# A change to a kernel

A Trainium2 kernel in raw Bass. Each change is traced through the code before it is run; then its result is given, and at the end why.

## The inputs

From the reference program:

~~~python
kernel_name = 'mk_metaformer_d2_conv_nchw256_r4_e6bd26'
~~~

The reference program's inputs, by name, type and shape:

~~~text
x: float32 [8, 64, 32, 32]
L0_conv_Wq: float32 [128, 64]
L0_conv_bq: float32 [128]
L0_conv_Wk: float32 [16, 64]
L0_conv_bk: float32 [16]
L0_conv_Wv: float32 [16, 64]
L0_conv_bv: float32 [16]
L0_conv_Wout: float32 [64, 128]
L0_conv_bout: float32 [64]
L0_ffn_Wr: float32 [64, 8]
L0_ffn_br: float32 [8]
L0_ffn_W1: float32 [8, 64, 128]
L0_ffn_b1: float32 [8, 128]
L0_ffn_W2: float32 [8, 128, 64]
L0_ffn_b2: float32 [8, 64]
L0_ffn_gamma: float32 [64]
L0_ffn_beta: float32 [64]
L1_conv_weight: float32 [64, 64, 3, 3]
L1_ffn_gate_w: float32 [64, 8]
L1_ffn_gate_b: float32 [8]
L1_ffn_W1: float32 [8, 64, 128]
L1_ffn_b1: float32 [8, 128]
L1_ffn_W2: float32 [8, 128, 64]
L1_ffn_b2: float32 [8, 64]
~~~

## The kernel

This version passes the check below. Parts that the changes do not touch are left out, as marked.

~~~python
from contextlib import ExitStack
import numpy as np
import concourse.bass as bass
from concourse import mybir
F32 = mybir.dt.float32
F32R = mybir.dt.float32r
I32 = mybir.dt.int32
ALU = mybir.AluOpType
ACT = mybir.ActivationFunctionType
X = mybir.AxisListType.X
B, C, H, W = 8, 64, 32, 32
S = H * W
P = 128
TILES = S // P
PAIRS = B // 2
HEADS, KD = 8, 16
E, F = 8, 128
UNITS = 4 * PAIRS
UT_ = 2
HALF = S // 2
TAPS = 9
CAPACITY = float(-(-B * S * 5 // (4 * E)))
LN_C_EPS, LN_T_EPS = 1e-6, 1e-5
K_ID, K_CEN, K_IC, K_HEAD, K_REV, K_PAIR, K_HL = 0, 128, 256, 512, 520, 528, 530
# ... lines 25 to 30 left out
    def done(self, instruction):
        instruction.then_inc(self.sem, 1)
        self.n += 1
# ... lines 34 to 52 left out
    vec=(
        "a_normalise+1 b_probs f_gated9-1 b_first f_gated10-1 b_second b_weights f_gated11-1 a_sum+2 f_gated12-1 "
        "f_gated13-1 a_ss0+2 f_gated14-1 f_gated15-1 a_zn+2 b_residual+1 b_centre+1 f_gated0 f_gated1 b_ss+1 "
        "a_residual+2 f_gated2 f_gated3 b_normalise+1 f_gated4 a_centre+2 f_gated5 f_gated6 a_ss1+2 b_logits+1 "
        "f_gated7 f_gated8"
    ).split(),
# ... lines 59 to 76 left out
    vec=(
        "sum_squares2_0 normalise1_1+1 query_max3 order_rows0+2 normalise2_0 set_bo+1 order_rows1+2 query_max0+1 "
        "sum_squares2_1 query_sum3 key_max+1 normalise2_1 query_max1+1 query_sum0+1 key_norm+1 sum_squares2_2 "
        "query_sum1+1 pick_context+1 normalise2_2 block_diagonal+1 set_layer0+1 set_layer1-1 set_conv "
        "sum_squares2_3 sum_squares1_0+2 query_max2+1 normalise2_3 sum_squares1_1+2 normalise1_0+2 set_bq+2 "
        "query_sum2+1"
# ... lines 83 to 106 left out
        for par in range(2):
            period(eng.snap(2 * i + (MOST_AHEAD + par)), par, plan, parts, lambda name, b, ahead: True)
    for b in range(B - MOST_AHEAD, B + MOST_AHEAD):
        period(b, b % 2, plan, parts, image_exists)
def pair_periods(name, parts):
    parts, plan = dict(parts), ATTENTION_PLAN[name]
    assert sorted(parts) == sorted(name for name, _ in parts_of(plan))
    for p in range(-MOST_AHEAD, PAIRS + MOST_AHEAD):
        period(p, p % 2, plan, parts,
               lambda name, p, ahead: p + ahead == 0 or 0 < p + ahead < PAIRS and not name.startswith("set_"))
def largest(vec, steps, p, n, vals, rev, m, eq, rank, q, onehot):
    wide = [p, n, E]
    steps.wait()
    steps.done(vec.tensor_reduce(m, vals, X, ALU.max))
    steps.wait()
    if n == 1:
        steps.done(vec.scalar_tensor_tensor(rank, vals, m, rev.unsqueeze(1), ALU.is_equal, ALU.mult))
    else:
        steps.done(vec.tensor_tensor(eq, vals, m.unsqueeze(2).broadcast_to(wide), ALU.is_equal))
        steps.wait()
        steps.done(vec.tensor_tensor(rank, eq, rev.unsqueeze(1).broadcast_to(wide), ALU.mult))
    steps.wait()
    steps.done(vec.tensor_reduce(q, rank, X, ALU.max))
    steps.wait()
    steps.done(vec.tensor_tensor(onehot, rank, q.unsqueeze(2).broadcast_to(wide), ALU.is_equal))
def without(vec, steps, rest, first, probs):
    steps.wait()
    steps.done(vec.scalar_tensor_tensor(rest, first, -2.0, probs, ALU.mult, ALU.add))
def build(nc, x, consts, wqb, bq2, wkv, bkv, wout, bout2, wr, br, w1a, b1a, w2ta, b2ta, gammab, betab,
          wconv, wcs, gw, gbb, w1b, b1b, w2b, b2b, selb, out):
    ctx = ExitStack()
    with ctx:
        def sb(name, shape, dt=F32):
            return ctx.enter_context(nc.sbuf_tensor(name, shape, dt))
        def tiles(ap):
            return ap.rearrange("p (t c) -> p t c", c=C)
        def sem(name):
            return ctx.enter_context(nc.semaphore(name))
        K = sb("K", [P, K_N])
        ident = K[:, K_ID:K_ID + P]
        cen = K[:, K_CEN:K_CEN + P]
        ic = K[:, K_IC:K_IC + 256]
        headmask = K[:, K_HEAD:K_HEAD + HEADS]
        rev = K[:, K_REV:K_REV + E]
        pairmask = K[0:32, K_PAIR:K_PAIR + 2]
        hlmask = K[0:32, K_HL:K_HL + 2]
        ident_r = sb("ident_r", [P, P], F32R)
        ones_r = sb("ones_r", [C, P], F32R)
# ... lines 155 to 168 stand in the diff
        W1A = sb("W1A", [P, E, 2, F], F32R)
        B1A = sb("B1A", [F, E])
        HB = sb("HB", [F, 2, HALF])
        W2TA = HB[0:C, :, :].rearrange("p a (e f) -> p (a e) f", f=F)
        W2A = sb("W2A", [F, E, C])
        B2TA = sb("B2TA", [C, E])
        B2A = sb("B2A", [E, C])
        GAMMA = sb("GAMMA", [P, C])
        BETA = sb("BETA", [P, C])
        WCstage = W1stage[:, 0:5, :].rearrange("p a n -> p (a n)")[:, 0:TAPS * C].rearrange("p (t c) -> p t c", c=C)
        WC = sb("WC", [P, 3, 5, C], F32R)
        WCS = W1stage[:, 0:5, :].rearrange("p a n -> p (a n)")[:, 0:C * TAPS]
        CSCALE = sb("CSCALE", [P, 1])
        GWstage = sb("GWstage", [P, E])
        GW = sb("GW", [P, 2, E], F32R)
        GBB = sb("GBB", [P, TILES, E])
        W1B = sb("W1B", [P, E, 2, F], F32R)
        B1B = sb("B1B", [F, E])
        W2B = sb("W2B", [F, E, C])
# ... lines 188 to 196 stand in the diff
        UTR = sb("UTR", [P, B, S], F32R)
        XR = T[:, :, :, :].rearrange("p (q i) t c -> p q (i t c)", i=2)
        usum = sb("usum", [P, B, 4])
        SQ1 = sb("SQ1", [P, TILES, P])
        ss1 = sb("ss1", [P, 2 * TILES])
        var1 = sb("var1", [P, 2 * TILES])
        rstd1_ = sb("rstd1", [P, 2 * TILES])
        XNT = sb("XNT", [P, TILES, P])
        XN = sb("XN", [P, 2, S])
        KV = sb("KV", [C, S])
        nkmax = sb("nkmax", [32, 1])
        ksum = sb("ksum", [32, 1])
        rksum = sb("rksum", [32, 1])
        r01 = sb("r01", [32, 2])
        KVT = sb("KVT", [P, TILES, C])
        Z = sb("Z", [32, HEADS, KD])
        BD = sb("BD", [P, 2, HEADS, KD])
        M = sb("M", [P, 2, 2, P])
        qmax = sb("qmax", [P, 32])
        QS = sb("QS", [P, 2, 512])
        qsum = sb("qsum", [P, 32])
        rqsum = sb("rqsum", [P, 2, 32])
        QT = sb("QT", [P, 2, 4, P])
        SQ2 = sb("SQ2", [P, 2, 4, C])
        ss2 = sb("ss2", [P, 2, 4])
        var2 = sb("var2", [P, 2, 4])
        rstd2 = sb("rstd2", [P, 2, 4])
        US = sb("US", [P, 2, 4, 2, C], F32R)
        pow_half = sb("pow_half", [P, 2 * TILES])
        u8 = sb("u8", [P, E])
        R = sb("R", [E, 32, E])
        RV = sb("RV", [E, 16, 1])
        Rq = sb("Rq", [E, 2, 1])
        vals = sb("vals", [E, 4])
        D1 = KV[0:E, 0:B * C].rearrange("p (b c) -> p b c", c=C)
        D2 = sb("D2", [E, B, 4])
        wdT = sb("wdT", [E, E])
        b2row = sb("b2row", [E, C])
        WI = sb("WI", [P, B, 4])
        IDX = sb("IDX", [1, B * 2], I32)
        B2A_b = SQ2[:, :, :, :].rearrange("p k r c -> p (k r) c")
        gelu_table = sb("gelu_table", [E, 1])
        W1S = sb("W1S", [P, 2, 2, F], F32R)
        B1S = sb("B1S", [F, 2])
        W2S = sb("W2S", [F, 2, C])
        HA = XC[:, 0:2, :]
        ZA, SQA, ZN, ZG = (tiles(XN[:, k // 2, (k % 2) * HALF:(k % 2 + 1) * HALF]) for k in range(4))
        ssA = sb("ssA", [P, TILES])
        varA = sb("varA", [P, TILES])
        rstdA = sb("rstdA", [P, TILES])
        sumA = sb("sumA", [P, TILES])
        TA = sb("TA", [P, TILES, C])
        XA = XNT[:, :, 0:C]
        V = XNT[:, :, C:P]
        VS = US[:, :, :, :, :].rearrange("p k r a c -> p (k r) a c")
        VP = sb("VP", [P, 2, H + 2, W + 2], F32R)
        CV = sb("CV", [P, HALF])
        TF = QT[:, :, :, :].rearrange("p k r (h c) -> p k r h c", c=C)
        sumB = sb("sumB", [P, TILES])
        XB = SQ1[:, :, 0:C]
        SQB = SQ1[:, :, C:P]
        ssB = sb("ssB", [P, TILES])
        varB = sb("varB", [P, TILES])
        rstdB = sb("rstdB", [P, TILES])
        EN = tiles(QS[:, 0, :])
        ES = sb("ES", [P, TILES, 2, C], F32R)
        ET = sb("ET", [P, 2, S], F32R)
        G = sb("G", [P, 10, TILES, E])
# ... lines 265 to 271 stand in the diff
        ps = ctx.enter_context(nc.psum_tensor("ps", [P, 8, HALF], F32))
        s = {name: sem(name) for name in (
            "ld_const", "ld_x0", "ld_x", "ld_att", "ld_ffn0", "ld_conv", "ld_ffn1", "ld_w1b", "ld_sel", "memsets", "set_dve", "set_w2",
            "set_woc", "set_bo", "set_wocev", "set_w2ev", "set_b2ev",
            "x", "centred", "sq1", "ss1", "var1", "rstd1", "xn_tok", "xnT", "xn", "kv_ps", "kv", "kmax", "kexp",
            "rk", "kvT_ps", "kvT", "ctx", "z", "ctxT", "bd", "m_ps", "m",
            "q_ps", "qmax", "qsub", "qexp", "qsum", "rqsum", "qnorm", "qT_ps", "qT", "at_open", "att", "t_res", "sq2",
            "ss2", "var2", "rstd2", "u", "uhi", "ulo", "uT_ps", "uT",
            "router_dve", "router_pe", "router_act", "u_biased", "t_beta",
            "a_sel", "a_h", "a_gelu", "a_z_ps", "a_zc", "a_zT", "a_z", "a_sq", "a_ss", "a_var", "a_rstd", "a_zn", "a_zg", "a_t",
            "a_sum", "a_xc", "a_v", "a_vhi", "a_vlo", "a_vT", "a_img",
            "b_conv", "b_cv", "b_cvT", "b_t", "b_sum", "b_xc", "b_sq", "b_ss", "b_var", "b_rstd", "b_en", "b_ehi",
            "b_elo", "b_eT", "b_et", "b_gate", "b_lg", "b_exp", "b_top", "b_cw", "b_cwT", "b_cwt",
            "f_h", "f_gelu", "f_cw", "f_hg", "f_start", "f_w2", "f_out", "f_stored",
        )}
        block = ctx.enter_context(nc.Block())
        SA = ps[:, 0:2, :].rearrange("p a n -> p (a n)")
        Q_BANK, QT_BANK, AT_BANK, UT_BANK = (2, 3), 4, (5, 6), 7
        A_BANK, B_BANK, V_BANK, H_BANK, CW_BANK, ACC_BANK = 0, 1, 2, (3, 4), (5, 6), 7
        def image(tile, b):
            return tile[:, bass.ds(b, 1), :, :].rearrange("p a t c -> p (a t) c")
        def f32(ap):
            return ap.bitcast(F32)
        SET_BQ, SET_BO, SET_W1A, SET_SIGNS, SET_CONV, SET_W1B, SET_F1 = 3, 5, 7, 9, 11, 13, 20
        LD_ATT, LD_FFN0, LD_FFN1 = 6 * 16, 8 * 16, 5 * 16
        @block.sync
        def _(sp):
            xp = x.rearrange("(q i) c n -> q (i c) n", i=2)
            sp.dma_start(K[:, :], consts).then_inc(s["ld_const"], 16)
            sp.dma_start(XR[:, 0, :], xp[0]).then_inc(s["ld_x0"], 16)
            for dst, src in ((WKV[:, :], wkv), (BKV[:, :], bkv), (WQB[:, :], wqb), (BQ2[:, :], bq2),
                             (WOUT[:, :], wout), (BOUT2[:, :], bout2)):
                sp.dma_start(dst, src).then_inc(s["ld_att"], 16)
            sp.dma_start(XR[:, 1:PAIRS, :], xp[1:PAIRS].rearrange("q p n -> p q n")).then_inc(s["ld_x"], 16)
            for dst, src in ((WR[:, :], wr), (BR[:, :], br), (W1stage[:, :, :], w1a), (B1A[:, :], b1a),
                             (W2TA[:, :, :], w2ta), (B2TA[:, :], b2ta), (GAMMA[:, :], gammab), (BETA[:, :], betab)):
                sp.dma_start(dst, src).then_inc(s["ld_ffn0"], 16)
            for dst, src in ((GWstage[:, :], gw), (GBB[:, :, :], gbb), (B1B[:, :], b1b),
                             (W2B[:, :, :], w2b), (B2stage[:, :], b2b)):
                sp.dma_start(dst, src).then_inc(s["ld_ffn1"], 16)
            for dst, src, step, sig in ((WCstage, wconv, SET_W1A, "ld_conv"), (WCS, wcs, SET_SIGNS, "ld_conv"),
                                        (W1stage[:, :, :], w1b, SET_CONV, "ld_w1b"),
                                        (SELstage, selb, SET_W1B, "ld_sel")):
                sp.wait_ge(s["set_dve"], step)
                sp.dma_start(dst, src).then_inc(s[sig], 16)
            with sp.Fori(0, B) as b:
                sp.wait_ge(s["f_out"], b + 1)
                sp.dma_start(out[bass.ds(b, 1), :, :].rearrange("a c n -> c (a n)"), OUT).then_inc(s["f_stored"], 16)
            sp.wait_ge(s["f_stored"], 16 * B)
# ... lines 321 to 327 stand in the diff
                pool.tensor_tensor(out_, var, pow_half[:, 0:n], ALU.pow).then_inc(s[rstd_sem], 1)
            def rstd1(h):
                def part(p, par):
                    cols = slice(h * TILES, (h + 1) * TILES)
                    rstd(var1[:, cols], rstd1_[:, cols], TILES, 2 * p + h + 1, "var1", "rstd1")
                return part
            def qnorm(g):
                def part(p, par):
                    n = 4 * p + g
                    pool.wait_ge(s["rqsum"], n + 1)
                    q = QS[:, n % 2, :].rearrange("p (g d) -> p g d", d=KD)
                    pool.tensor_tensor(q, q, rqsum[:, n % 2, :].unsqueeze(2).broadcast_to([P, 32, KD]), ALU.mult)\
                        .then_inc(s["qnorm"], 1)
                return part
            def rstd2_(g):
                def part(p, par):
                    n = 4 * p + g
                    rstd(var2[:, n % 2, :], rstd2[:, n % 2, :], 4, n + 1, "var2", "rstd2")
                return part
            def ulo(g):
                def part(p, par):
                    n, k = 4 * p + g, g % 2
                    pool.wait_ge(s["uhi"], n + 1)
                    hi = f32(US[:, k, :, 0, :]).rearrange("p (j b) c -> p b j c", b=2)
                    lo = US[:, k, :, 1, :].rearrange("p (j b) c -> p b j c", b=2)
                    for i in range(2):
                        ins = pool.tensor_tensor(lo[:, i], U[:, 2 * p + i, UT_ * g:UT_ * g + UT_, :], hi[:, i],
                                                 ALU.subtract)
                    ins.then_inc(s["ulo"], 1)
                return part
            pool.wait_ge(s["memsets"], 1)
            pair_periods("pool", [(f"rstd1_{h}", rstd1(h)) for h in range(2)]
                         + [(f"{name}{g}", part(g)) for g in range(4)
                            for name, part in (("qnorm", qnorm), ("rstd2_", rstd2_), ("ulo", ulo))])
            pool.wait_ge(s["ld_ffn0"], LD_FFN0)
            pool.wait_ge(s["t_res"], UNITS)
            with pool.Fori(0, B) as b:
                pool.tensor_tensor(image(T, b), image(T, b), BETA[:, :].unsqueeze(1).broadcast_to([P, TILES, C]),
                                   ALU.add).then_inc(s["t_beta"], 1)
            pool.wait_ge(s["router_dve"], RD_B2)
            with pool.Fori(0, B) as b:
                pool.tensor_tensor(image(U, b), image(U, b),
                                   B2A_b[:, bass.ds(b, 1), :].broadcast_to([P, TILES, C]),
                                   ALU.add).then_inc(s["u_biased"], 1)
            def a_rstd(k):
                return lambda b, par: rstd(varA[:, :], rstdA[:, :], TILES, 2 * b + k + 1, "a_var", "a_rstd")
            def b_rstd(b, par):
# ... lines 375 to 378 left out
        def _(pe):
# ... lines 380 to 387 left out
                    for t in range(4 * h, 4 * h + 4):
                        ins = mm(SA[:, t * P:(t + 1) * P], XC[:, p, t * P:(t + 1) * P], cen, start=True, stop=True)
                    ins.then_inc(s["centred"], 1)
                return part
            def xn_to_channels(h):
                def part(p, par):
                    pe.wait_ge(s["xn_tok"], 2 * p + h + 1)
                    for t in range(4 * h, 4 * h + 4):
                        ins = pe.transpose(SA[:, t * P:(t + 1) * P], XNT[:, t, :], ident)
                    ins.then_inc(s["xnT"], 1)
                return part
            def keys_values(h):
                def part(p, par):
                    pe.wait_ge(s["xn"], 2 * p + h + 1)
                    if p == 0:
                        pe.wait_ge(s["ld_att"], LD_ATT)
                    mm(ps[0:C, h, :], WKV[:, :], XN[:, p % 2, h * HALF:(h + 1) * HALF], start=True, stop=True)\
                        .then_inc(s["kv_ps"], 1)
                return part
            def kv_to_tokens(p, par):
                pe.wait_ge(s["kexp"], p + 1)
                for t in range(TILES):
                    ins = pe.transpose(SA[:, t * C:(t + 1) * C], KV[:, t * P:(t + 1) * P], ident[0:C, 0:C])
                ins.then_inc(s["kvT_ps"], 1)
            def context(p, par):
                pe.wait_ge(s["kvT"], p + 1)
                for t in range(TILES):
                    ins = mm(ps[0:32, 1, 0:32], KVT[:, t, 0:32], KVT[:, t, 32:64], start=(t == 0), stop=(t == TILES - 1))
                ins.then_inc(s["ctx"], 1)
            def context_turned(p, par):
                pe.wait_ge(s["z"], 2 * (p + 1))
                mm(ps[:, 0, 0:32], Z[:, :, :].rearrange("p h e -> p (h e)"), ident[0:32, 0:32], start=True, stop=True)\
                    .then_inc(s["ctxT"], 1)
            def context_out(p, par):
                pe.wait_ge(s["bd"], p + 1)
                if p == 0:
                    pe.wait_ge(s["set_wocev"], 1)
                for i in range(2):
                    ins = mm(ps[:, 1, i * P:(i + 1) * P], BD[:, i].rearrange("p h d -> p (h d)"), WOC[:, :],
                             start=True, stop=True)
                ins.then_inc(s["m_ps"], 1)
            def queries(g):
                def part(p, par):
                    n = 4 * p + g
                    q = ps[:, Q_BANK[n % 2], :]
                    pe.wait_ge(s["xn"], 2 * p + g // 2 + 1)
# ... lines 434 to 440 stand in the diff
                    for j in range(UT_):
                        t = UT_ * g + j
                        ins = mm(q[:, j * 256:(j + 1) * 256], XN[:, p % 2, t * P:(t + 1) * P], WQB[:, :],
                                 start=False, stop=(j == UT_ - 1))
                    ins.then_inc(s["q_ps"], 1)
                return part
            def q_to_channels(g):
                def part(p, par):
                    n = 4 * p + g
                    pe.wait_ge(s["qnorm"], n + 1)
                    if n >= 1:
                        pe.wait_ge(s["qT"], n)
                    for r in range(4):
                        ins = pe.transpose(ps[:, QT_BANK, r * P:(r + 1) * P], QS[:, n % 2, r * P:(r + 1) * P], ident)
                    ins.then_inc(s["qT_ps"], 1)
                return part
            def residual(g):
                def part(p, par):
                    n = 4 * p + g
                    a = ps[:, AT_BANK[n % 2], :]
                    if n == 0:
                        pe.wait_ge(s["set_dve"], SET_BO)
                        pe.wait_ge(s["set_wocev"], 1)
                    if n >= 2:
                        pe.wait_ge(s["u"], n - 1)
                    mm(a, ones_r[:, :], BOR, start=True, stop=False, skip_group_check=True)
                    for j in range(UT_):
                        t = UT_ * g + j
                        ins = mm(a[:, j * 256:(j + 1) * 256], XC[:, p, t * P:(t + 1) * P], ic, start=False, stop=False,
                                 skip_group_check=True)
                    ins.then_inc(s["at_open"], 1)
                return part
            def attend(g):
                def part(p, par):
                    n = 4 * p + g
                    a = ps[:, AT_BANK[n % 2], :]
                    pe.wait_ge(s["m"], p + 1)
                    pe.wait_ge(s["qT"], n + 1)
                    for r in range(4):
                        ins = mm(a[:, r * P:(r + 1) * P], QT[:, n % 2, r, :], M[:, p % 2, r % 2, :],
                                 start=False, stop=(r == 3), skip_group_check=True)
                    ins.then_inc(s["att"], 1)
                return part
            def u_to_channels(g):
                def part(p, par):
                    n = 4 * p + g
# ... lines 487 to 530 left out
            def a_hidden(n):
                def part(b, par):
# ... lines 533 to 538 left out
                    for w in range(2):
                        ins = mm(ps[:, A_BANK, :], W1S[:, k, w, :],
                                 UTR[:, bass.ds(b, 1), c * HALF:(c + 1) * HALF].rearrange("p a n -> p (a n)"),
# ... lines 542 to 544 left out
            def a_output(b, par):
                pe.wait_ge(s["a_gelu"], 4 * b + 4)
                for k in range(2):
                    for c in range(2):
                        ins = mm(ps[c * C:(c + 1) * C, A_BANK, :], W2S[:, k, :], HA[:, k, c * HALF:(c + 1) * HALF],
# ... lines 550 to 565 left out
            def b_conv(k):
                def part(b, par):
# ... lines 568 to 570 left out
                    for r in range(2 * k, 2 * k + 2):
                        for dx in range(3):
                            ins = mm(ps[:, B_BANK, :],
                                     WC[:, dx, 3 - r:5 - r, :].rearrange("p k c -> p (k c)"),
                                     VP[:, par, r:r + H - 1:2, dx:dx + W], start=(r == 0 and dx == 0),
# ... lines 576 to 579 left out
            def b_to_tokens(b, par):
                pe.wait_ge(s["b_cv"], b + 1)
                for j in range(4):
                    ins = pe.transpose(ps[:, B_BANK, j * P:(j + 1) * P], CV[:, j * P:(j + 1) * P], ident)
                ins.then_inc(s["b_cvT"], 1)
            def b_to_channels(h):
                def part(b, par):
# ... lines 587 to 589 left out
                    for j in range(4):
                        ins = pe.transpose(ps[:, B_BANK, j * P:(j + 1) * P].bitcast(F32R),
# ... lines 592 to 594 left out
            def b_gates(b, par):
                pe.wait_ge(s["b_et"], 2 * (b + 1))
                for t in range(TILES):
                    ins = mm(ps[:, B_BANK, t * 2 * E:(t + 1) * 2 * E], ET[:, par, t * P:(t + 1) * P],
                             GW[:, :, :].rearrange("p k e -> p (k e)"), start=True, stop=True)
                ins.then_inc(s["b_gate"], 1)
            def b_gates_turned(h):
                def part(b, par):
# ... lines 603 to 605 left out
                    for j in range(4):
                        ins = pe.transpose(ps[0:32, B_BANK, j * P:(j + 1) * P].bitcast(F32R),
# ... lines 608 to 611 left out
            def f_hidden(m):
                e, c = m // 2, m % 2
                def part(b, par):
# ... lines 615 to 617 left out
                    for w in range(2):
                        ins = mm(ps[:, H_BANK[m % 2], :], W1B[:, e, w, :], ET[:, par, c * HALF:(c + 1) * HALF],
# ... lines 620 to 622 left out
            def f_gate(m):
                e, c = m // 2, m % 2
                def part(b, par):
                    ge(pe, s["f_hg"], 16 * b + m - 1)
                    mm(ps[:, CW_BANK[m % 2], :], SEL[:, e, :], CWT[:, par, c * HALF:(c + 1) * HALF],
                       start=True, stop=True).then_inc(s["f_cw"], 1)
                return part
            def f_start(b, par):
                ge(pe, s["f_out"], b)
                for c in range(2):
                    mm(acc, B2B[:, (1 - c) * C:(3 - c) * C], CWT[:, par, c * HALF:(c + 1) * HALF],
                       start=(c == 0), stop=False, skip_group_check=True)
                for j in range(4):
                    ins = mm(acc[:, j * P:(j + 1) * P], TF[:, par, j].rearrange("p h c -> p (h c)"), ident,
                             start=False, stop=False, skip_group_check=True)
                ins.then_inc(s["f_start"], 1)
            def f_output(e):
                def part(b, par):
                    pe.wait_ge(s["f_hg"], 16 * b + 2 * e + 2)
                    for c in range(2):
                        ins = mm(acc[c * C:(c + 1) * C, :], W2B[:, e, :], HG[:, (2 * e + c) % 4, :],
                                 start=False, stop=(e == E - 1), skip_group_check=True)
                    ins.then_inc(s["f_w2"], 1)
                return part
            pe.wait_ge(s["set_dve"], SET_F1)
            every = range(SLOTS)
            periods(pe, PLAN["pe"], dict(
                [(f"f_hidden{m}", f_hidden(m)) for m in every]
                    + [(f"a_hidden{n}", a_hidden(n)) for n in range(4)]
                    + [("a_output", a_output), ("a_z_turned", a_z_turned), ("a_vT0", a_vT(0)), ("a_vT1", a_vT(1)),
                       ("b_conv0", b_conv(0)), ("b_conv1", b_conv(1)), ("b_to_tokens", b_to_tokens), ("b_to_channels0", b_to_channels(0)),
                       ("b_to_channels1", b_to_channels(1)), ("b_gates", b_gates),
                       ("b_gates_turned0", b_gates_turned(0)), ("b_gates_turned1", b_gates_turned(1))]
                    + [(f"f_gate{m}", f_gate(m)) for m in every]
                    + [("f_start", f_start)]
                    + [(f"f_output{e}", f_output(e)) for e in range(E)]))
        @block.vector
        def _(vec):
            vr = vec.tensor_reduce
            tt = vec.tensor_tensor
            st = steps_of(vec, s["set_dve"])
            def split(hi, lo, whole):
                st.done(vec.tensor_copy(hi, whole))
                st.wait()
                st.done(tt(lo, whole, f32(hi), ALU.subtract))
            def bias_rows(rows, src):
                view = rows.rearrange("p (k n) -> p k n", n=P)
                src = src.unsqueeze(1).broadcast_to([C, 4, P])
                st.done(vec.tensor_copy(view, src))
                st.wait()
                st.done(tt(view[32:C], src[32:C], f32(view[32:C]), ALU.subtract))
            def set_bq(p, par):
# ... lines 675 to 680 stand in the diff
                vec.wait_ge(s["set_bo"], 1)
                bias_rows(BOR, ps[0:C, 7, 0:P])
                assert st.n == SET_BO
            def set_layer0(p, par):
                vec.wait_ge(s["ld_ffn0"], LD_FFN0)
                split(W1A[:, :, 0, :], W1A[:, :, 1, :], W1stage[:, :, :])
                assert st.n == SET_W1A
            def set_conv(p, par):
# ... lines 689 to 695 stand in the diff
                vec.wait_ge(s["ld_conv"], 32)
                st.done(vr(CSCALE[:, :], WCS, X, ALU.add, apply_absolute_value=True))
                st.wait()
                st.done(vec.tensor_scalar(CSCALE[:, :], CSCALE[:, :], 1.0 / (C * TAPS), None, ALU.mult))
                assert st.n == SET_CONV
            def set_layer1(p, par):
                vec.wait_ge(s["ld_w1b"], 16)
                split(W1B[:, :, 0, :], W1B[:, :, 1, :], W1stage[:, :, :])
                assert st.n == SET_W1B
                vec.wait_ge(s["ld_ffn1"], LD_FFN1)
# ... lines 706 to 718 stand in the diff
                vec.tensor_scalar(var, ss, 1.0 / C, eps, ALU.mult, ALU.add).then_inc(s[var_sem], 1)
            def order_rows(h):
                def part(p, par):
                    vec.wait_ge(s["ld_x0" if p == 0 else "ld_x"], 16)
                    vec.tensor_copy(XC[:, p, h * HALF:(h + 1) * HALF].rearrange("p (y x) -> p y x", x=W),
                                    XR[:, p, :].rearrange("p (y h x) -> p h y x", h=2, x=W)[:, h])\
                        .then_inc(s["x"], 1)
                return part
            def sum_squares1(h):
                def part(p, par):
                    vec.wait_ge(s["sq1"], 2 * p + h + 1)
                    cols = slice(h * TILES, (h + 1) * TILES)
                    vr(ss1[:, cols], SQ1[:, 4 * h:4 * h + 4, :].rearrange("p t (b c) -> p (t b) c", b=2), X, ALU.add)\
                        .then_inc(s["ss1"], 1)
                    variance(ss1[:, cols], var1[:, cols], LN_C_EPS, 2 * p + h + 1, "ss1", "var1")
                return part
            def normalise1(h):
                def part(p, par):
                    vec.wait_ge(s["rstd1"], 2 * p + h + 1)
                    tt(XNT[:, 4 * h:4 * h + 4, :].rearrange("p t (b c) -> p (t b) c", b=2), tiles(ps[:, h, :]),
                       rstd1_[:, h * TILES:(h + 1) * TILES].unsqueeze(2).broadcast_to([P, TILES, C]), ALU.mult)\
                        .then_inc(s["xn_tok"], 1)
                return part
            def key_max(p, par):
                vec.wait_ge(s["kv"], 2 * p + 2)
                vr(nkmax[:, :], KV[0:32, :], X, ALU.max, negate=True).then_inc(s["kmax"], 1)
            def key_norm(p, par):
                vec.wait_ge(s["kexp"], p + 1)
                vec.reciprocal(rksum[:, :], ksum[:, :]).then_inc(s["rk"], 1)
                vec.wait_ge(s["rk"], 2 * p + 1)
                vec.tensor_scalar(r01[:, :], pairmask, rksum[:, 0:1], None, ALU.mult).then_inc(s["rk"], 1)
            def pick_context(p, par):
                vec.wait_ge(s["ctx"], p + 1)
                vec.wait_ge(s["rk"], 2 * p + 2)
                own = [ps[0:32, 1, i * KD:(i + 1) * KD].unsqueeze(1).broadcast_to([32, HEADS, KD]) for i in range(2)]
                vec.tensor_scalar(Z[:, :, :], own[0], r01[:, 0:1], None, ALU.mult).then_inc(s["z"], 1)
                vec.wait_ge(s["z"], 2 * p + 1)
                vec.scalar_tensor_tensor(Z[:, :, :], own[1], r01[:, 1:2], Z[:, :, :], ALU.mult, ALU.add)\
                    .then_inc(s["z"], 1)
            def block_diagonal(p, par):
                vec.wait_ge(s["ctxT"], p + 1)
                for i in range(2):
                    ins = tt(BD[:, i], ps[:, 0, i * KD:(i + 1) * KD].unsqueeze(1).broadcast_to([P, HEADS, KD]),
                             headmask.unsqueeze(2).broadcast_to([P, HEADS, KD]), ALU.mult)
                ins.then_inc(s["bd"], 1)
            def query_max(g):
# ... lines 765 to 824 left out
            rd.done(vec.scalar_tensor_tensor(R[:, 0, :], ps[0:E, QT_BANK, 0:E], 1.0 / S, BR[:, :], ALU.mult, ALU.add))
# ... lines 826 to 835 left out
            rd.done(vec.tensor_scalar(R[:, 3, :], ps[0:E, QT_BANK, 0:E], float(S), CAPACITY, ALU.mult, ALU.max))
            rd.done(vec.tensor_scalar(R[:, 5, :], ps[0:E, QT_BANK, 0:E], float(S), CAPACITY, ALU.mult, ALU.is_gt))
# ... lines 838 to 927 left out
            def b_residual(b, par):
                vec.wait_ge(s["b_cvT"], b + 1)
                tt(TF[:, par], by_pairs(TA[:, :, :]), paired(ps[:, B_BANK, :]), ALU.add).then_inc(s["b_t"], 1)
# ... lines 931 to 946 left out
            def b_logits(b, par):
                vec.wait_ge(s["b_gate"], b + 1)
                steps = steps_of(vec, s["b_lg"], 4 * b)
                parts = ps[:, B_BANK, 0:TILES * 2 * E].rearrange("p (t k e) -> p k t e", k=2, e=E)
# ... lines 951 to 999 left out
        def _(act):
            av = act.activation
            def square1(h):
                def part(p, par):
                    act.wait_ge(s["centred"], 2 * p + h + 1)
                    av(SQ1[:, 4 * h:4 * h + 4, :].rearrange("p t c -> p (t c)"), ps[:, h, :], ACT.Square)\
                        .then_inc(s["sq1"], 1)
                return part
            def channels1(h):
                def part(p, par):
# ... lines 1010 to 1012 left out
                    av(XN[:, p % 2, h * HALF:(h + 1) * HALF], ps[:, h, :], ACT.Copy).then_inc(s["xn"], 1)
                return part
            def keys_values(h):
                def part(p, par):
# ... lines 1017 to 1019 left out
                    av(KV[:, h * HALF:(h + 1) * HALF], ps[0:C, h, :], ACT.Identity, bias=BKV[:, 0:1])\
                        .then_inc(s["kv"], 1)
                return part
            def key_exp(p, par):
                act.wait_ge(s["kmax"], p + 1)
                av(KV[0:32, :], KV[0:32, :], ACT.Exp, bias=nkmax[:, 0:1], accum_out=ksum[:, 0:1])\
                    .then_inc(s["kexp"], 1)
            def tokens_kv(p, par):
                act.wait_ge(s["kvT_ps"], p + 1)
                av(KVT[:, :, :].rearrange("p t c -> p (t c)"), SA[:, 0:TILES * C], ACT.Copy).then_inc(s["kvT"], 1)
            def outputs(p, par):
# ... lines 1031 to 1033 left out
                av(M[:, p % 2].rearrange("p i n -> p (i n)"), ps[:, 1, 0:2 * P], ACT.Copy).then_inc(s["m"], 1)
            def query_exp(g):
                def part(p, par):
                    n = 4 * p + g
                    act.wait_ge(s["qsub"], n + 1)
                    av(QS[:, n % 2, :], QS[:, n % 2, :], ACT.Exp).then_inc(s["qexp"], 1)
                return part
            def query_channels(g):
                def part(p, par):
# ... lines 1043 to 1046 left out
                    av(QT[:, n % 2].rearrange("p r n -> p (r n)"), ps[:, QT_BANK, :], ACT.Copy).then_inc(s["qT"], 1)
                return part
            def residual(g):
                def part(p, par):
# ... lines 1051 to 1055 left out
                    av(SQ2[:, k], ps[:, AT_BANK[k], :].rearrange("p (r x c) -> p r x c", x=2, c=C)[:, :, 1, :],
                       ACT.Square).then_inc(s["sq2"], 1)
                    for i in range(2):
                        ins = av(T[:, 2 * p + i, UT_ * g:UT_ * g + UT_, :], a[:, :, i, 0, :], ACT.Copy)
                    ins.then_inc(s["t_res"], 1)
                return part
            def u_channels(g):
                def part(p, par):
# ... lines 1064 to 1066 left out
                    for i in range(2):
                        ins = av(UTR[:, 2 * p + i, UT_ * g * P:UT_ * (g + 1) * P].rearrange("p (j n) -> p j n", n=P),
                                 src[:, :, i, :], ACT.Copy, accum_out=usum[:, 2 * p + i, g:g + 1])
                    ins.then_inc(s["uT"], 1)
                return part
            def set_outputs(p, par):
                act.wait_ge(s["set_woc"], 1)
                av(WOC[:, :], ps[:, 6, 0:P], ACT.Copy).then_inc(s["set_wocev"], 1)
# ... lines 1075 to 1081 left out
            av(W2A[:, :, :].rearrange("p e c -> p (e c)"), ps[:, Q_BANK[0], :], ACT.Copy).then_inc(s["set_w2ev"], 1)
            av(B2A[:, :], ps[0:E, Q_BANK[1], 0:C], ACT.Copy).then_inc(s["set_b2ev"], 1)
            act.wait_ge(s["router_dve"], RD_MAX1)
            av(R[:, 1, :], R[:, 0, :], ACT.Exp, bias=RV[:, 0], accum_out=RV[:, 1]).then_inc(s["router_act"], 1)
            act.wait_ge(s["router_dve"], RD_MAX2)
            av(R[:, 7, :], R[:, 6, :], ACT.Exp, bias=RV[:, 3], accum_out=RV[:, 4]).then_inc(s["router_act"], 1)
            act.wait_ge(s["router_dve"], RD_DIFF)
            av(RV[:, 8], RV[:, 10], ACT.Exp, scale=-1.0).then_inc(s["router_act"], 1)
            av(gelu_table[:, :], R[:, 1, 0:1], ACT.Gelu)
            def a_select(b, par):
                ge(act, s["a_z_ps"], b)
                for k in range(2):
                    e = act.value_load(IDX[0:1, bass.ds(2 * b + k, 1)], min_val=0, max_val=E - 1)
                    av(W1S[:, k], f32(W1A[:, bass.ds(e, 1), :, :]).rearrange("p a k f -> p (a k) f"), ACT.Copy)
                    av(B1S[:, k:k + 1], B1A[:, bass.ds(e, 1)], ACT.Copy)
                    av(W2S[:, k, :], W2A[:, bass.ds(e, 1), :].rearrange("p a c -> p (a c)"), ACT.Copy,
                       scale=WI[:, bass.ds(b, 1), k:k + 1].rearrange("p a k -> p (a k)")).then_inc(s["a_sel"], 1)
            def a_gelu(n):
                def part(b, par):
                    k, c = n // 2, n % 2
                    if n == 0:
                        act.wait_ge(s["a_sel"], 2 * (b + 1))
                    act.wait_ge(s["a_h"], 4 * b + n + 1)
                    av(HA[:, k, c * HALF:(c + 1) * HALF], ps[:, A_BANK, :], ACT.Gelu, bias=B1S[:, k:k + 1])\
                        .then_inc(s["a_gelu"], 1)
                return part
            def a_z_copy(b, par):
                act.wait_ge(s["a_z_ps"], b + 1)
                av(ZC, ps[:, A_BANK, :], ACT.Copy).then_inc(s["a_zc"], 1)
            def a_square(k):
                def part(b, par):
                    act.wait_ge(s[("a_z", "a_xc")[k]], b + 1)
                    av(SQA[:, :, :], (ZA, XA)[k][:, :, :], ACT.Square).then_inc(s["a_sq"], 1)
                return part
            def a_image(h):
                def part(b, par):
                    act.wait_ge(s["a_vT"], 2 * b + h + 1)
                    if h == 0:
                        ge(act, s["b_conv"], b - 1)
                    av(VP[:, par, h + 1:h + H:2, 1:W + 1],
                       ps[:, V_BANK, :].rearrange("p (y x) -> p y x", x=W), ACT.Copy).then_inc(s["a_img"], 1)
                return part
            def b_scale(b, par):
                act.wait_ge(s["b_conv"], b + 1)
                av(CV[:, :], ps[:, B_BANK, :], ACT.Copy, scale=CSCALE[:, 0:1]).then_inc(s["b_cv"], 1)
            def b_square(b, par):
                act.wait_ge(s["b_xc"], b + 1)
                av(SQB[:, :, :], XB[:, :, :], ACT.Square).then_inc(s["b_sq"], 1)
            def b_channels(h):
                def part(b, par):
                    act.wait_ge(s["b_eT"], 2 * b + h + 1)
                    av(ET[:, par, h * HALF:(h + 1) * HALF], ps[:, B_BANK, :], ACT.Copy).then_inc(s["b_et"], 1)
                return part
            def b_exp(b, par):
                act.wait_ge(s["b_lg"], 4 * b + 4)
                av(G[:, 1], G[:, 1], ACT.Exp).then_inc(s["b_exp"], 1)
# ... lines 1138 to 1144 stand in the diff
                def part(b, par):
                    act.wait_ge(s["f_h"], 16 * b + m + 1)
                    ge(act, s["f_hg"], 16 * b + m - 1)
                    av(HB[:, m % 2, :], ps[:, H_BANK[m % 2], :], ACT.Gelu, bias=B1B[:, m // 2:m // 2 + 1])\
                        .then_inc(s["f_gelu"], 1)
                return part
            def f_result(b, par):
                act.wait_ge(s["f_w2"], 8 * b + 8)
                ge(act, s["f_stored"], 16 * b)
                for h in range(2):
                    ins = av(OUT.rearrange("p (y h x) -> p h y x", h=2, x=W)[:, h],
                             ps[h * C:(h + 1) * C, ACC_BANK, :].rearrange("p (y x) -> p y x", x=W), ACT.Copy)
                ins.then_inc(s["f_out"], 1)
            act.wait_ge(s["set_w2ev"], 1)
            act.wait_ge(s["router_dve"], RD_IDX)
            periods(act, PLAN["act"], dict(
                [(f"f_gelu{m}", f_gelu(m)) for m in range(SLOTS)]
                    + [("f_result", f_result), ("a_z_copy", a_z_copy)]
                    + [("a_select", a_select)]
                    + [(f"a_hidden{n}", a_gelu(n)) for n in range(4)]
                    + [("a_square0", a_square(0)), ("a_square1", a_square(1)), ("a_image0", a_image(0)),
                       ("a_image1", a_image(1)), ("b_scale", b_scale),
                       ("b_square", b_square), ("b_channels0", b_channels(0)),
                       ("b_channels1", b_channels(1)), ("b_exp", b_exp),
                       ("b_gates_out0", b_gates_out(0)), ("b_gates_out1", b_gates_out(1))]))
RD_U8, RD_MAX1, RD_P1 = 1, 3, 5
RD_MAX2 = 12
RD_DIFF = RD_MAX2 + 2 + 4 + 1 + 4 + 1
RD_D2 = RD_DIFF + 5
RD_WD = RD_D2 + 2
RD_IDX = RD_WD + 2
RD_WDT = RD_IDX + 1
RD_D1 = RD_WDT + 2
RD_B2 = RD_D1 + 1
def constants():
    k = np.zeros((P, K_N), np.float32)
    eye = np.eye(C, dtype=np.float32)
    c = eye - np.float32(1.0 / C)
    k[:, K_ID:K_ID + P] = np.eye(P)
    for i in range(2):
        rows = slice(i * C, (i + 1) * C)
        k[rows, K_CEN + i * C:K_CEN + (i + 1) * C] = c
        k[rows, K_IC + i * P:K_IC + i * P + C] = eye
        k[rows, K_IC + i * P + C:K_IC + (i + 1) * P] = c
        k[i * KD:(i + 1) * KD, K_PAIR + i] = 1.0
        k[i * KD:(i + 1) * KD, K_HL + i] = 1.0
    for h in range(HEADS):
# ... lines 1192 to 1197 left out
def kernel(**inputs):
# ... lines 1199 to 1220 left out
    arrays = dict(
        x=a["x"].reshape(B, C, S), consts=k, wqb=wqb, bq2=bq2, wkv=wkv, bkv=bkv, wout=a["L0_conv_Wout"],
# ... lines 1223 to 1235 left out
    out = nc.dram_tensor("out", (B, C, S), F32, kind="ExternalOutput").ap()
# ... lines 1237 to 1239 left out
~~~

## The check

Each version is built for the chip and then run in the instruction-level simulator with its race detector on. The run must end, and the outputs must be finite and agree with the reference within bounds. A version can fail by a data race, a semaphore race, a deadlock, NaN or inf, wrong values, a read of memory that it has not written, or a refusal by the build. The simulator fills memory that was never written with NaN and refuses most reads of bytes that still belong to an earlier tile.

## Change 1, to the kernel above

~~~diff
--- before.py
+++ after.py
@@ -155,14 +155,14 @@
         ones = sb("ones", [E, P])
         WQB = sb("WQB", [P, 256])
         BQ2 = sb("BQ2", [C, P])
-        CWTB = sb("CWTB", [C, 2 * S], F32R)
-        BQR = CWTB[:, 0:512]
+        CWTB = sb("CWTB", [P, 2 * S], F32R)
+        BQR = CWTB[0:C, 0:512]
         WKV = sb("WKV", [P, C])
         BKV = sb("BKV", [C, 1])
         WOUT = sb("WOUT", [C, P])
         BOUT2 = sb("BOUT2", [C, C])
         WOC = sb("WOC", [P, P])
-        BOR = CWTB[:, 512:1024]
+        BOR = CWTB[0:C, 512:1024]
         WR = sb("WR", [P, E])
         BR = sb("BR", [E, E])
         W1stage = sb("W1stage", [P, E, F])
@@ -188,9 +188,9 @@
         B2stage = sb("B2stage", [32, C])
         B2hi = sb("B2hi", [32, C], F32R)
         B2lo = sb("B2lo", [32, C])
-        B2B = sb("B2B", [32, 3 * C], F32R)
+        B2B = sb("B2B", [P, 3 * C], F32R)
         SELstage = W1stage[0:32, :, :]
-        SEL = sb("SEL", [32, E, P], F32R)
+        SEL = sb("SEL", [P, E, P], F32R)
         XC = sb("XC", [P, PAIRS, S])
         T = sb("T", [P, B, TILES, C])
         U = sb("U", [P, B, TILES, C])
@@ -265,7 +265,7 @@
         gv = sb("gv", [P, 4, TILES])
         gq = sb("gq", [P, 2, TILES])
         CWS = sb("CWS", [P, TILES, 4, E], F32R)
-        CWT = CWTB[0:32, :].rearrange("p (k n) -> p k n", k=2)
+        CWT = CWTB[:, :].rearrange("p (k n) -> p k n", k=2)
         HG = XC[:, 2:4, :].rearrange("p a (k n) -> p (a k) n", k=2)
         ZC = QS[:, 1, :]
         OUT = W1stage[0:C, :, :].rearrange("p a n -> p (a n)")
@@ -321,7 +321,9 @@
         @block.gpsimd
         def _(pool):
             for tile, value in ((pow_half[:, :], -0.5), (ones[:, :], 1.0), (f32(ones_r[:, :]), 1.0),
-                                (f32(VP[:, :, :, :]), 0.0), (f32(B2B[:, :]), 0.0), (f32(WC[:, :, :, :]), 0.0)):
+                                (f32(CWTB[:, :]), 0.0),
+                                (f32(VP[:, :, :, :]), 0.0), (f32(B2B[:, :]), 0.0), (f32(WC[:, :, :, :]), 0.0),
+                                (f32(SEL[:, :, :]), 0.0)):
                 pool.memset(tile, value).then_inc(s["memsets"], 1)
             def rstd(var, out_, n, k, var_sem, rstd_sem):
                 pool.wait_ge(s[var_sem], k)
@@ -434,7 +436,7 @@
                     if n == 0:
                         pe.wait_ge(s["ld_att"], LD_ATT)
                         pe.wait_ge(s["set_dve"], SET_BQ)
-                        pe.wait_ge(s["memsets"], 5)
+                        pe.wait_ge(s["memsets"], 6)
                     if n >= 2:
                         pe.wait_ge(s["qsub"], n - 1)
                     mm(q, ones_r[:, :], BQR, start=True, stop=False)
@@ -675,6 +677,7 @@
                 vec.wait_ge(s["ld_const"], 16)
                 st.done(vec.tensor_copy(ident_r[:, :], ident))
                 vec.wait_ge(s["ld_att"], LD_ATT)
+                vec.wait_ge(s["memsets"], 4)
                 bias_rows(BQR, BQ2[:, :])
                 assert st.n == SET_BQ
             def set_bo(p, par):
@@ -689,7 +692,7 @@
                 vec.wait_ge(s["ld_conv"], 16)
                 st.done(vec.tensor_scalar(WCstage, WCstage, 0.0, 2.0, ALU.is_gt, ALU.mult))
                 st.wait()
-                vec.wait_ge(s["memsets"], 6)
+                vec.wait_ge(s["memsets"], 7)
                 st.done(vec.tensor_scalar(WC[:, :, 1:4, :], WCstage.rearrange("p (x y) c -> p x y c", x=3), -1.0, None,
                                           ALU.add))
                 assert st.n == SET_SIGNS
@@ -706,13 +709,14 @@
                 split(GW[:, 0, :], GW[:, 1, :], GWstage[:, :])
                 split(B2hi[:, :], B2lo[:, :], B2stage[:, :])
                 st.wait()
-                vec.wait_ge(s["memsets"], 5)
+                vec.wait_ge(s["memsets"], 6)
                 st.done(vec.tensor_scalar(B2lo[:, :], B2lo[:, :], hlmask[:, 1:2], None, ALU.mult))
                 st.wait()
-                st.done(vec.scalar_tensor_tensor(B2B[:, C:2 * C], f32(B2hi[:, :]), hlmask[:, 0:1], B2lo[:, :],
+                st.done(vec.scalar_tensor_tensor(B2B[0:32, C:2 * C], f32(B2hi[:, :]), hlmask[:, 0:1], B2lo[:, :],
                                                  ALU.mult, ALU.add))
                 vec.wait_ge(s["ld_sel"], 16)
-                st.done(vec.tensor_copy(SEL[:, :, :], SELstage))
+                vec.wait_ge(s["memsets"], 8)
+                st.done(vec.tensor_copy(SEL[0:32, :, :], SELstage))
                 assert st.n == SET_F1, st.n
             def variance(ss, var, eps, k, ss_sem, var_sem):
                 vec.wait_ge(s[ss_sem], k)
@@ -1138,7 +1142,7 @@
             def b_gates_out(h):
                 def part(b, par):
                     act.wait_ge(s["b_cwT"], 2 * b + h + 1)
-                    av(CWT[:, par, h * HALF:(h + 1) * HALF], ps[0:32, B_BANK, :], ACT.Copy)\
+                    av(CWT[0:32, par, h * HALF:(h + 1) * HALF], ps[0:32, B_BANK, :], ACT.Copy)\
                         .then_inc(s["b_cwt"], 1)
                 return part
             def f_gelu(m):
~~~

### Trace

1. Hunks in order.
   - CWTB grows from C (64) to P (128) rows. BQR and BOR become CWTB[0:C, ...] over columns 0:512 and 512:1024.
   - B2B and SEL grow from 32 to 128 rows.
   - CWT becomes all 128 rows of CWTB, viewed as [P, 2, 1024].
   - The GpSimd memset list gains CWTB in fourth place and SEL in last place.
   - PE `queries`, n == 0: the `memsets` wait goes 5 to 6.
   - Vector `set_bq`: new wait `memsets` 4.
   - Vector `set_conv`: wait 6 to 7.
   - Vector `set_layer1`: wait 5 to 6, output B2B[0:32, C:2C], a new wait of 8, and output SEL[0:32].
   - ACT `b_gates_out`: destination becomes CWT[0:32, par, ...].

2. Memset counts. The old order was pow_half 1, ones 2, ones_r 3, VP 4, B2B 5, WC 6. The new order is pow_half 1, ones 2, ones_r 3, CWTB 4, VP 5, B2B 6, WC 7, SEL 8. The waits compare as follows: `set_bq` needs CWTB and waits for 4; `set_conv` writes WC and waits for 7; the B2B write waits for 6; the SEL copy waits for 8; PE waits for 6, which covers ones, ones_r, CWTB, VP and B2B. Pool's own `pool.wait_ge(s["memsets"], 1)` wants pow_half, still number 1. Every printed wait names the right memset.

3. Can one count be met by different increments? Every printed increment of `memsets` comes from the one Pool loop. The Trainium skill (TensorE and PSUM pages) gives the GpSimd queue as strict FIFO, per Q7, and the GPSIMD page has an instruction complete only when all eight cores have signalled. Each core takes memset k before k+1, so the completion of k+1 on all cores implies the completion of k on all. A value of 6 therefore cannot arrive with CWTB unfinished. The memsets write disjoint tensors, so the warning about reading another core's partitions does not arise among them.

4. Do the new waits close a cycle? The eight memsets precede every Pool wait and have no condition of their own. Vector at `memsets` 4 and 8, and PE at 6, therefore wait only for work that always completes. The `set_dve` count is not altered: `st.done` calls are the same in number, so SET_BQ = 3, SET_BO = 5, SET_CONV = 11, SET_W1B = 13 and SET_F1 = 20 hold. From 13: two GW steps, two B2 steps, the B2lo multiply, the B2B write and the SEL copy give 20. The SP queue's waits at 7, 9, 11 and 13 are still met.

5. Is BQR cleared by the new memset after it is filled? `vec.wait_ge(s["memsets"], 4)` stands before `bias_rows(BQR, ...)`, so CWTB is zero first. BOR is filled in `set_bo`, whose assertion needs st.n = 5 following the 3 of `set_bq`; the plan has `set_bq+2` and `set_bo+1`, so `set_bq` runs one period earlier on the same queue. BOR therefore comes after the wait as well. Each view keeps [64, 512], and `rows.rearrange("p (k n) -> p k n", n=P)` gives [64, 4, 128], matching `broadcast_to([C, 4, P])`. `mm(q, ones_r[:, :], BQR, ...)` still contracts 64 rows on both sides.

6. The gate product: `mm(ps[:, CW_BANK[m % 2], :], SEL[:, e, :], CWT[:, par, c * HALF:(c + 1) * HALF])`. The stationary operand is now [128, 128] and the moving one [128, 512], so the contraction of 128 agrees and the output is one bank of 512 fp32. What do the extra rows hold?
   - SEL rows 32:128 hold zero from memset 8; rows 0:32 come from SELstage, [32, 8, 128], into [32, 8, 128].
   - CWT par 0 is columns 0:1024. Rows 32:63 hold the low parts of the bias rows, src minus the rounded src; rows 64:127 hold zero.
   - CWT par 1 is columns 1024:2048. Rows 32:127 hold zero from memset 4.

   Are the leftover bias values harmful? They are differences of loaded or computed biases, finite, and meet zero weights. The sum gains only zeros. No row is unwritten, so the NaN filling is not met.

7. The same question for `f_start`: `mm(acc, B2B[:, (1 - c) * C:(3 - c) * C], CWT[:, par, ...])`. For c = 0 the columns are 64:192, for c = 1 they are 0:128. B2B was zeroed over all 128 rows and 192 columns; only [0:32, 64:128] is rewritten. Rows 32:127 are zero in both slices, and the leftover bias values again multiply zero. B2hi and B2lo have 32 rows, matching the 32-row output. `hlmask` also has 32 rows, so that Vector instruction's inputs and output agree and start at partition 0.

8. Who orders the new reads on PE? PE waits for SET_F1 = 20 before the last periods. The twentieth step is the SEL copy, which Vector issues after seeing `memsets` 8. PE's own wait of 6 in `queries` covers CWTB and B2B directly. Rows 32:63 of BQR and BOR were written by Vector by steps 3 and 5, also below 20. All new rows are written once before any gate product and never again, because ACT's destination is `CWT[0:32, par, ...]`.

9. ACT writes of rows 0:32, traced. At b = 0, par = 0, h = 0 it writes columns 0:512, where BQR stood. PE's BQR and BOR reads come before `b_gates_turned`, on the same queue; ACT waits for `b_cwT`, which comes after them. MATMULs complete in program order by the Trainium skill's TensorE page, so this is ordered. At b = 2 it rewrites par 0, read by f_gate at b = 0. The row range ACT writes is the old one and PE reads those rows in the same instructions, so that ordering is unaltered. At b = 7 it writes par 1 likewise. The source `ps[0:32, B_BANK, :]` has 32 rows, so the destination had to be cut to 32, and it is. ACT's first write over memset data also follows: `b_cwT` comes from PE after its `memsets` wait.

10. Other users of renumbered memsets. ACT's VP writes in `a_image` wait for `a_vT`, from PE after its wait of 6, and VP is now 5. PE's WC reads follow SET_F1, and Vector had waited for 7. Does `residual` at n = 0 need its own wait for ones_r? It lacks one in the printed code, but its `set_dve` wait of SET_BO implies Vector passed `memsets` 4, and ones_r is 3. Lines left out could hold a further wait on `memsets`; nothing printed depends on one.

11. Space and legality. The note on allocation says a tile with fewer partitions still reserves its bytes on all 128, so CWTB stays 8192 bytes, SEL 4096 and B2B 768 per partition. Growth is zero. The added memsets are SBUF writes by GpSimd through `f32(...)`, the form used for ones_r, VP, B2B and WC. A contraction of 128 rows fits the array, and both operands of each widened product are F32R.

12. Race between row tiles in PSUM: could a K of 128 bring two row tiles into one bank? A full-height product uses all row groups, so the gate and start products no longer occupy only the first row tile; adjacent products into ACC_BANK, such as the TF one with K = 128, take the full height already. `W2B` has 128 rows too. No new mixture appears.

13. Weighing. No step left a fault. The riskiest new access is the read of CWT rows 32:127 in the gate product; it is closed by `(f32(CWTB[:, :]), 0.0)` with Vector's wait of 4 for initialisation and `(f32(SEL[:, :, :]), 0.0)` with the wait of 8 for the value. The remaining doubt is in the left-out lines. The forecast is that the version passes.

Verdict before the run: it passes the check (chance of passing: 93 in 100).

### Result

The version passed the check. It also gave the right result on a Trainium2 chip.

## Why change 1 passed

A near version failed with a data race:

~~~text
RaceCondition: Serialization hazard (Pool instruction with Q7 core 4 writing SBUF partitions 64-79 then Pool instruction with Q7 core 0 writing SBUF partitions 64-79): the earlier instruction is Pool instruction #11 and engine Pool is only synchronized with Pool instructions through #4 when the current instruction issues; two Q7 cores both reading, or both writing, the same 16 SBUF partitions at the same time can corrupt data and hang the Pool engine (seen on trn2 hardware). Make the Pool engine wait for the earlier instruction's completion before it issues the current one.
Earlier instruction:
[cut]
~~~

From that version to this one (the hunks that bear on the fault; 4 others are left out):

~~~diff
--- before.py
+++ after.py
@@ -322,7 +322,7 @@
         def _(pool):
             for tile, value in ((pow_half[:, :], -0.5), (ones[:, :], 1.0), (f32(ones_r[:, :]), 1.0),
+                                (f32(CWTB[:, :]), 0.0),
                                 (f32(VP[:, :, :, :]), 0.0), (f32(B2B[:, :]), 0.0), (f32(WC[:, :, :, :]), 0.0),
-                                (f32(SEL[:, :, :]), 0.0), (f32(CWTB[C:P, :]), 0.0),
-                                (f32(CWTB[32:C, S:2 * S]), 0.0)):
+                                (f32(SEL[:, :, :]), 0.0)):
                 pool.memset(tile, value).then_inc(s["memsets"], 1)
             def rstd(var, out_, n, k, var_sem, rstd_sem):
@@ -678,4 +678,5 @@
                 st.done(vec.tensor_copy(ident_r[:, :], ident))
                 vec.wait_ge(s["ld_att"], LD_ATT)
+                vec.wait_ge(s["memsets"], 4)
                 bias_rows(BQR, BQ2[:, :])
                 assert st.n == SET_BQ
~~~

Every printed Pool memset now starts at partition 0. Since Q7 cores are counted from the operand's start partition, core k always writes the same 16 partitions, and each core works in order, so two cores never write one group together.

The near version split the clear into `(f32(CWTB[C:P, :]), 0.0)` and `(f32(CWTB[32:C, S:2 * S]), 0.0)`. The first starts at partition 64, so core 0 writes 64-79, while the 128-row SEL memset just before it has core 4 on 64-79. The message names exactly those cores and partitions. That SEL is the earlier instruction is only likely, because the message does not name the tile. The rule (two cores writing the same 16 partitions need a completion wait) comes from the message, not from disjoint bytes.

The line that prevents it is `(f32(CWTB[:, :]), 0.0)`, one clear from partition 0. It now covers the bias rows too, so it must precede them: `vec.wait_ge(s["memsets"], 4)` before `bias_rows(BQR, BQ2[:, :])` ensures that. Zero SEL and B2B rows 32:127 then meet finite CWT values, so the products gain only zeros.

The trace in hindsight. The forecast was right, and steps 2, 5, 6 and 7 carry the counts, the clear before the bias and the zero products. The core hazard was not closed. Step 3 rests on "disjoint tensors" and considers only reads of another core's partitions; what protects the memsets is their common start at partition 0.

Step 8 is false: "All new rows are written once before any gate product". Rows 32:63 of columns 0:1024 are written three times: the memset, the `tensor_copy` in `bias_rows`, then its subtraction.

Step 10 left unseen `memsets` waits open; the pass shows no fault from them in the simulator, and the chip's result was right as well.

To carry over. When a change adds or splits a GpSimd memset, compare its start partition with those of all earlier Pool instructions that the Pool engine is not yet synchronized with: with different starts, different Q7 cores can write the same 16 partitions even in separate tensors, and then a completion wait or an explicit drain is needed.
